# A change to a kernel

A Trainium2 kernel in raw Bass. Each change is traced through the code before it is run; then its result is given, and at the end why.

## The inputs

From the reference program:

~~~python
kernel_name = 'mk_adaln_ffn_d2_seqx_r8_7d9d22'
~~~

The reference program's inputs, by name, type and shape:

~~~text
x: float32 [64, 32, 512]
itok_B_0_7: int32 [64]
itok_B_2182_4065: int32 [64]
itok_B_6_15: int32 [64]
_lenS: int32 [64]
L0_cond_W_sess: float32 [8, 32, 64]
L0_cond_b_sess: float32 [8, 64]
L0_cond_W2: float32 [64, 32]
L0_cond_b2: float32 [32]
L0_ffn_qweight: int32 [64, 512]
L0_ffn_qzeros: int32 [4, 64]
L0_ffn_scales: float16 [4, 512]
L0_ffn_bias: float16 [512]
L1_cond_base_weight: float32 [512, 512]
L1_cond_base_bias: float32 [512]
L1_cond_lora_A_w: float32 [32, 16, 512]
L1_cond_lora_B_w: float32 [32, 512, 16]
L1_ffn_W: float32 [512, 512]
L1_ffn_b: float32 [512]
L1_ffn_A: float32 [512, 32]
L1_ffn_Bmat: float32 [32, 512]
L1_ffn_LiMEs: float32 [8, 32]
~~~

## The kernel

This version passes the check below. Parts that the changes do not touch are left out, as marked.

~~~python
from contextlib import ExitStack
import concourse.bass as bass
from concourse import mybir
F32 = mybir.dt.float32
F32R = mybir.dt.float32r
F16 = mybir.dt.float16
I32 = mybir.dt.int32
ALU = mybir.AluOpType
ACT = mybir.ActivationFunctionType
AX = mybir.AxisListType
P = 128
def adaln_ffn_program(nc, x, sess_ids, seq_lens, lora_ids, chan_counts, W_sess, b_sess, W2, b2,
                      qweight, qzeros, scales, bias16_in, Wb, bb, lora_A, lora_B, W, b, A, Bmat, LiMEs, out):
    NB, C, D = x.shape
    NT = NB * C // P
    BT = P // C
    NS, _, HID = W_sess.shape
    NA, RK, _ = lora_A.shape
    KC = D // P
    R32, NE = A.shape[1], LiMEs.shape[0]
    RH = BT * RK
    NZ = 2 * NE + R32
    ZW = 64
    AZW = RH + ZW
    NX = 2 * KC + 1
    EPS, WEPS = 1e-6, 1e-9
    DEPTH = 3
    x_rows = x.rearrange("b c t -> (b c) t")
    out_rows = out.rearrange("b c t -> (b c) t")
    L_hi_dram = nc.dram_tensor("L_hi_dram", [NA * RK, D], F32).ap()
    L_lo_dram = nc.dram_tensor("L_lo_dram", [NA * RK, D], F32).ap()
    L_z_dram = nc.dram_tensor("L_z_dram", [NA * RK, 2 * ZW], F32).ap()
    with ExitStack() as ctx:
        def sb(name, shape, dt):
            return ctx.enter_context(nc.sbuf_tensor(name, shape, dt))
        def sem(name):
            return ctx.enter_context(nc.semaphore(name))
        x_all = sb("x_all", [P, NT, D], F32)
        xT_all = sb("xT_all", [P, NT, NX, P], F32R)
        ATG = sb("ATG", [P, 2, KC, D], F32R)
        WT = sb("WT", [P, 2, KC, D], F32R)
        Wbs = sb("Wbs", [P, 2, KC, D], F32R)
        xT = sb("xT", [P, 2, NX, P], F32R)
        az = sb("az", [P, 2 * KC * 2 * AZW], F32R)
        gel = sb("gel", [P, 2, D], F32)
        x1s = sb("x1s", [P, 2, D], F32)
        wide = sb("wide", [P, D], F32)
        zlo = sb("zlo", [P, AZW], F32)
        W16 = sb("W16", [P, KC, D], F16)
        c16 = sb("c16", [P, D], F16)
        cT16 = sb("cT16", [P, D], F16)
        f16 = sb("f16", [P, D], F16)
        mask16 = sb("mask16", [P, D], F16)
        iota16 = sb("iota16", [P, D], F16)
        bias16 = sb("bias16", [P, D], F16)
        wsel = sb("wsel", [P, 2, HID], F32)
        wbd = sb("wbd", [P, 2, BT, HID], F32)
        lz = sb("lz", [P, 2, 2 * ZW], F32R)
        cz = sb("cz", [P, NZ], F32)
        zall = sb("zall", [P, NT, NZ], F32)
        Bstk = sb("Bstk", [P, D], F32R)
        Rz = sb("Rz", [P, 2, KC, ZW], F32R)
        ident = sb("ident", [P, P], F32)
        ident16 = sb("ident16", [P, P], F16)
        ids_i = sb("ids_i", [P, 4, NB], I32)
        ids_f = sb("ids_f", [P, 4, NB], F32)
        m32 = sb("m32", [P, BT], F32)
        m16 = sb("m16", [P, 2, BT], F32)
        m4 = sb("m4", [P, 4, BT], F32)
        hmask = sb("hmask", [P, BT, RK], F32)
        blk = sb("blk", [P, NT, NE], F32)
        sel = sb("sel", [P, 5, NT], F32)
        idx_w = sb("idx_w", [P, NT], I32)
        idx_l = sb("idx_l", [P, NT], I32)
        idxw = sb("idxw", [P, 2], I32)
        idxl = sb("idxl", [P, 4], I32)
        pid_i = sb("pid_i", [P, 4], I32)
        pid_f = sb("pid_f", [P, 4], F32)
        mch = sb("mch", [P, NT, BT], F32)
        bsess = sb("bsess", [P, NT * 2], F32)
        W2bd = sb("W2bd", [P, 2, C], F32)
        b2col = sb("b2col", [P, 1], F32)
        fA = sb("fA", [P, KC, R32], F32)
        liT = sb("liT", [R32, NE], F32)
        bb_raw = sb("bb_raw", [P, KC], F32)
        bz = sb("bz", [P, NE], F32)
        hmf = sb("hmf", [P, RH], F32)
        hs = sb("hs", [P, 2, P], F32)
        small = sb("small", [P, 16], F32)
        oddp = sb("oddp", [P, 1], F32)
        W_raw = gel, x1s
        Wb_raw = x_all[:, 4:8, :]
        lA_raw = x_all[:, 8:12, :]
        lB_raw = x_all[:, 12:16, :].rearrange("p s (a j r) -> p (s a) j r", j=KC, r=RK)
        xT_flat = xT_all[:, :, :, :].rearrange("p t k c -> p (t k c)")
        lBs = xT_flat[:, 12 * NX * P:12 * NX * P + 2 * KC * D].rearrange("p (s j n) -> p s j n", s=2, j=KC)
        bbB = xT_flat[:, 11 * NX * P:11 * NX * P + 2 * KC * P].rearrange("p (s j n) -> p s j n", s=2, j=KC)
# ... lines 98 to 110 left out
        L_az = az[:, 0:4 * D].rearrange("p (b s n) -> p b s n", b=2, s=2)
        L_rows = [L_az[:, 0], L_az[:, 1], WT[:, 0, 0:2, :], WT[:, 0, 2:4, :]]
        zp = Wbs[:, 0, :, :].rearrange("p k d -> p (k d)").rearrange("p (t a r) -> p t a r", t=NT, r=R32).bitcast(F32)
        zT = Wbs[:, 1, :, :].rearrange("p k d -> p (k d)").rearrange("p (t c) -> p t c", t=NT)
        BD = gel[:, 0, :]
        zw = gel[:, 1, :].rearrange("p (t r) -> p t r", t=NT)
        rt = x1s[:, :, :].rearrange("p a (b n) -> p (a b) n", n=NT * NE)
        lrow = sb("lrow", [P, R32], F32)
        rowsel = sb("rowsel", [P, 2], F32)
        zsum = sb("zsum", [P, AZW], F32)
        ones2 = hs[0:2, 1, :]
        zTu = lz
        onehot, b_raw = hs[0:NS, 0, 0:NB], hs[0:NS, 1, 0:HID]
        li_raw = hmf[0:NE, 0:R32]
        ps = [ctx.enter_context(nc.psum_tensor(f"ps{i}", [P, D], F32)) for i in range(7)]
        ps_ct = ctx.enter_context(nc.psum_tensor("ps_ct", [P, 2 * D], F16))
        ps_hid, ps_c, ps_f, ps_x, ps_z = ps[0:2], ps[2], ps[3], ps[4], ps[5]
        ps_s = ps[6]
        A_bank = ps_x, ps_z, ps_c, ps_f
        L_bank = ps_z, ps_s, ps_s, ps_s
        G_bank = main_bank = ps[0:4]
        z_banks = ps_x, ps_z
        names_dma = ["ids", "w2", "bsess_in", "W0", "W1", "fA", "li", "q", "qz", "sc", "bias", "lA", "lB", "Wb", "bb",
                     "crow_in", "bz_in", "Bm", "lrow", "x0", "x1", "x2", "x3"]
        dma = {n: sem("dma_" + n) for n in names_dma}
# ... lines 136 to 138 left out
        s_const, s_ids, s_deq, s_setup_ps, s_setup_hi, s_setup_lo = (sem(n) for n in (
            "const_ready", "ids_ready", "dequant_done", "setup_psum", "setup_hi", "setup_lo"))
        s_lB_hi, s_lB_lo, s_Wb_hi, s_Wb_lo = (sem(n) for n in ("lB_hi", "lB_lo", "Wb_hi", "Wb_lo"))
        s_sp, s_sv = sem("small_psum"), sem("small_evac")
        s_chain = sem("dve_chain")
        s_bbB = sem("bbB_ready")
        s_bst = sem("Bmat_split")
        s_pool = sem("pool_chain")
        s_masks, s_zlo, s_zsum = sem("masks_ready"), sem("z_lo_copied"), sem("h_summed")
        s_lzp = sem("L_z_psum")
        s_gate = sem("gather_gate")
        s_wg = [sem("wsel_in0"), sem("wsel_in1")]
        s_lzd = [sem("lz_in0"), sem("lz_in1")]
        s_idxw, s_idxl, s_wbd, s_az = sem("idxw_ready"), sem("idxl_ready"), sem("wbd_ready"), sem("az_ready")
        s_hid, s_gelu, s_cond, s_mask, s_c16, s_ctp, s_cT, s_ffn, s_f16, s_b16, s_x1, s_xTp, s_hi, s_lo = (
            sem(n) for n in ("hid_psum", "gelu_done", "cond_psum", "tmask", "c16_ready", "ct_psum", "cT_ready",
                             "ffn_psum", "f16_ready", "f16_biased", "x1_ready", "x1T_psum", "x1T_hi", "x1T_lo"))
        s_hz, s_hm, s_hh, s_hs, s_hTp, s_hT, s_l48, s_zh = (
            sem(n) for n in ("hz_psum", "h_masked", "h_hi", "hs_ready", "hT_psum", "hT_ready", "z_psum", "z_ready"))
        s_x1st = [sem("x1_stored0"), sem("x1_stored1")]
        s_xTst = [sem("xT_stored0"), sem("xT_stored1")]
# ... lines 160 to 166 left out
        BSESS, LIT, D2, GZ, CZ, CROW = 1, 2, 3, 4, 5, 6
        R_MAX, R_SCALE, R_LOGITS, R_DIFF, R_W, R_WT = 1, 2, 3, 4, 5, 6
        class Step:
            def __init__(self, k, c):
                self.k, self.c = k, c
            def on(self, s):
                return not isinstance(self.k, int) or 0 <= self.c - s < NT
            def tile(self, s, plus=0):
                return 2 * self.k + (self.c - s + plus)
            def half(self, s, plus=0):
                return self.k + ((self.c - s) // 2 + plus)
            def par(self, s):
                return (self.c - s) % 2
            def past(self, s, back):
                return not isinstance(self.k, int) or self.c - s - back >= 0
        FIRST = DEPTH + 2
        LAST = NT - 1
        def run_phase_a(eng, body, after=()):
            after = dict(after)
            for n in range(FIRST):
                body(Step(0, n))
                if n in after:
                    after[n]()
            with eng.Fori(0, (LAST - FIRST) // 2) as k:
                body(Step(k, FIRST))
                body(Step(k, FIRST + 1))
            for n in range(LAST, NT + DEPTH):
                body(Step(0, n))
        def row(v):
            return v.rearrange("(a n) -> a n", a=1)
        @block.sync
        def _(sp):
            def load_x(g):
                sp.dma_start(x_all[:, 4 * g:4 * g + 4, :],
                             x_rows[4 * g * P:4 * (g + 1) * P, :].rearrange("(a p) t -> p a t", p=P)).then_inc(dma[f"x{g}"], 16)
            def load_W(i):
                sp.dma_start(W_raw[i][:, :, :],
                             W[2 * i * P:2 * (i + 1) * P, :].rearrange("(m p) o -> p m o", p=P)).then_inc(dma[f"W{i}"], 16)
            load_W(0)
            for i, ids in ((0, sess_ids), (2, lora_ids)):
                sp.dma_start(ids_i[:, i, :], row(ids).to_broadcast([P, NB])).then_inc(dma["ids"], 16)
            load_W(1)
            sp.dma_start(b_raw, b_sess).then_inc(dma["bsess_in"], 16)
            load_x(0)
            sp.dma_start(Wb_raw, Wb.rearrange("(p j) d -> p j d", j=KC)).then_inc(dma["Wb"], 16)
            sp.dma_start(q_i, qweight.unsqueeze(0).to_broadcast([2, D // 8, D])).then_inc(dma["q"], 16)
            for h in range(2):
                half = slice(64 * h, 64 * h + 64)
                sp.dma_start(qz_i[half, :],
                             qzeros.unsqueeze(1).to_broadcast([KC, P // 8, D // 8])).then_inc(dma["qz"], 16)
                sp.dma_start(scale16[half, :],
                             scales.unsqueeze(1).to_broadcast([KC, P // 8, D])).then_inc(dma["sc"], 16)
            sp.wait_ge(s_idxw, 2)
            sp.dma_start(lA_raw, lora_A.rearrange("a r d -> (a r) d").rearrange("(m p) d -> p m d", p=P)).then_inc(dma["lA"], 16)
            sp.dma_start(bias16[:, :], row(bias16_in).to_broadcast([P, D])).then_inc(dma["bias"], 16)
            sp.dma_start(bb_raw[:, :], bb.rearrange("(p j) -> p j", j=KC)).then_inc(dma["bb"], 16)
            sp.dma_start(lB_raw.rearrange("p a j r -> p a (j r)"),
                         lora_B.rearrange("a (p j) r -> p a (j r)", j=KC)).then_inc(dma["lB"], 16)
            sp.dma_start(bz[:, :], row(b)[:, 0:NE].to_broadcast([P, NE])).then_inc(dma["bz_in"], 16)
            sp.dma_start(lrow[:, :], LiMEs.unsqueeze(0).to_broadcast([P // NE, NE, R32])).then_inc(dma["lrow"], 16)
            sp.wait_ge(s_Wb_lo, KC)
            load_x(1)
            sp.wait_ge(s_setup_ps, 2 * KC)
            load_x(2)
            sp.wait_ge(s_lB_lo, KC)
            load_x(3)
            sp.wait_ge(s_deq, 1)
            sp.dma_start(bm_raw, Bmat.unsqueeze(0).to_broadcast([BT, R32, D])).then_inc(dma["Bm"], 16)
            def stores(n):
                if n.on(2):
                    sp.wait_ge(s_x1, n.tile(2, 1))
                    sp.dma_start(x_all[:, n.tile(2), :], x1s[:, n.par(2), :]).then_inc(s_x1st[n.par(2)], 16)
                if n.on(3):
                    sp.wait_ge(s_hT, n.tile(3, 1))
                    sp.dma_start(xT_all[:, n.tile(3), :, :].bitcast(F32), xT[:, n.par(3), :, :].bitcast(F32)).then_inc(s_xTst[n.par(3)], 16)
            def store_L_z():
                sp.wait_ge(s_Lz, 1)
                sp.dma_start(L_z_dram.rearrange("(m p) w -> p m w", p=P),
                             Lz_st.rearrange("p m s w -> p m (s w)").bitcast(F32)).then_inc(s_Lz_st, 16)
            def store_L(m):
                rows = slice(m * P, (m + 1) * P)
                sp.wait_ge(s_setup_lo, 2 * KC + m + 1)
                sp.dma_start(L_hi_dram[rows, :], L_st[:, m % 2, 0, :].bitcast(F32)).then_inc(s_L_st[m % 2], 16)
                sp.dma_start(L_lo_dram[rows, :], L_st[:, m % 2, 1, :].bitcast(F32)).then_inc(s_L_st[m % 2], 16)
            def store_last_L():
                store_L(3)
                sp.wait_ge(s_bst, 1)
                for m in range(2):
                    sp.wait_ge(s_L_st[m], 32 * KC // 2)
            def two_L():
                store_L(0)
                store_L(1)
                sp.wait_ge(s_Bm_split, 1)
                sp.dma_start(crow, row(b).to_broadcast([P, D])).then_inc(dma["crow_in"], 16)
            run_phase_a(sp, stores, {1: store_L_z, 2: two_L, 3: lambda: store_L(2),
                                     4: store_last_L})
            with sp.Fori(0, NT) as t:
                sp.wait_ge(s_out_r, t + 1)
                sp.dma_start(out_rows[bass.ts(t, P), :], x_all[:, t, :]).then_inc(s_out, 16)
            sp.wait_ge(s_out, 16 * NT)
        @block.gpsimd
        def _(pool):
            count = [0]
            def link(ins):
                count[0] += 1
                ins.then_inc(s_pool, 1)
                pool.wait_ge(s_pool, count[0])
            def band(ap, pattern, width, mult=1, base=0):
                link(nc.gpsimd.affine_select(out=ap, in_=ap, compare_op=ALU.is_ge, fill=0.0, base=base,
                                             pattern=pattern, channel_multiplier=mult))
                link(nc.gpsimd.affine_select(out=ap, in_=ap, compare_op=ALU.is_ge, fill=0.0, base=width - 1 - base,
                                             pattern=[[-s, c] for s, c in pattern], channel_multiplier=-mult))
# ... lines 279 to 284 left out
            band(m32[:, :], [[-C, BT]], C)
            band(m16[:, :, :], [[-P // 2, 2], [-RK, BT]], RK)
            pool.sem_inc(s_masks, 1)
            nc.gpsimd.iota(iota16[:, :], pattern=[[1, D]], base=0, channel_multiplier=0,
                           allow_small_or_imprecise_dtypes=True)
            link(nc.gpsimd.memset(W2bd[:, :, :], 0.0))
            pool.sem_inc(s_masks, 1)
            def late_masks():
                nc.gpsimd.memset(hmask[:, :, :], 1.0)
                nc.gpsimd.memset(blk[:, :, :], 1.0)
                pool.wait_ge(s_sp, BSESS)
                nc.gpsimd.memset(ones2, 1.0)
                link(nc.gpsimd.memset(rowsel[:, :], 1.0))
                band(hmask[:, :, :], [[-C, BT], [0, RK]], C)
                band(blk[:, :, :], [[-NE, NT], [0, NE]], NE)
                band(rowsel[:, :], [[-1, 2]], 1, base=-3 * R32)
                pool.sem_inc(s_masks, 1)
            def pool_lo(dst, src, hi, got, done):
                pool.wait_ge(*got)
                nc.gpsimd.tensor_tensor(dst, src, hi.bitcast(F32), ALU.subtract).then_inc(done, 1)
            def split_Wb():
                for j in range(KC):
                    pool_lo(Wbs[:, 1, j, :], Wb_raw[:, j, :], Wbs[:, 0, j, :], (s_Wb_hi, j + 1), s_Wb_lo)
            def split_lB():
                for j in range(KC):
                    pool_lo(lBs[:, 1, j, :].rearrange("p (a r) -> p a r", r=RK), lB_raw[:, :, j, :],
                            lBs[:, 0, j, :].rearrange("p (a r) -> p a r", r=RK), (s_lB_hi, j + 1), s_lB_lo)
            def gather_w(n, s):
                t, par = n.tile(s), n.par(s)
                if n.past(s, 2):
                    pool.wait_ge(s_wg[par], 16 * n.half(s))
                    pool.wait_ge(s_wbd, n.tile(s, -1))
                nc.gpsimd.tensor_copy(idxw[:, par:par + 1], idx_w[:, bass.ds(t, 1)]).then_inc(s_idxw, 1)
                pool.wait_ge(s_idxw, n.tile(s, 1))
                pool.sem_inc(s_gate, 1)
                nc.gpsimd.indirect_dma_start(
                    wsel[:, par, :], None, W_sess.rearrange("s c h -> (s c) h"),
                    bass.IndirectOffsetOnAxis(idxw[:, par:par + 1], 0)).then_inc(s_wg[par], 16)
            def make_wbd(n, s):
                t, par = n.tile(s), n.par(s)
                pool.wait_ge(s_wg[par], 16 * n.half(s, 1))
                if n.past(s, 2):
                    pool.wait_ge(s_hid, 2 * n.tile(s, -1))
                nc.gpsimd.tensor_tensor(
                    wbd[:, par, :, :], wsel[:, par, :].unsqueeze(1).to_broadcast([P, BT, HID]),
                    mch[:, t, :].unsqueeze(2).to_broadcast([P, BT, HID]), ALU.mult).then_inc(s_wbd, 1)
            def gather_a(n, s):
                t, par = n.tile(s), n.par(s)
                if n.past(s, 2):
                    pool.wait_ge(s_hz, n.tile(s, -1))
                for j in range(BT):
                    a = pool.value_load(ids_i[0:1, 2, bass.ds(4 * t + j, 1)], min_val=0, max_val=NA - 1)
                    last = nc.gpsimd.tensor_copy(
                        azv[:, par, :, :, RK * j:RK * j + RK],
                        ATG[:, :, :, bass.ds(a * RK, RK)].rearrange("p s k w -> p k s w"))
                    if j < BT - 1:
                        last.then_inc(s_pool, 1)
                last.then_inc(s_az, 1)
            def gather_lz(n, s):
                t, par = n.tile(s), n.par(s)
                if n.past(s, 2):
                    pool.wait_ge(s_lzd[par], 16 * n.half(s))
                    pool.wait_ge(s_l48, n.tile(s, -1))
                nc.gpsimd.tensor_copy(idxl[:, par:par + 1], idx_l[:, bass.ds(t, 1)]).then_inc(s_idxl, 1)
                pool.wait_ge(s_idxl, n.tile(s, 1))
                pool.sem_inc(s_gate, 1)
                nc.gpsimd.indirect_dma_start(
                    lz[:, par, :].bitcast(F32), None, L_z_dram,
                    bass.IndirectOffsetOnAxis(idxl[:, par:par + 1], 0)).then_inc(s_lzd[par], 16)
            pool.wait_ge(s_ids, 1)
            gather_w(Step(0, 0), 0)
            gather_w(Step(0, 1), 0)
# ... lines 357 to 383 left out
            def gather_L(t, u, reader=None):
                if reader is not None:
                    pool.wait_ge(s_main, reader)
                nc.gpsimd.tensor_copy(idxl[:, u:u + 1], idx_l[:, bass.ds(t, 1)]).then_inc(s_li, 1)
                pool.wait_ge(s_li, t + 1)
                pool.sem_inc(s_gate, 1)
                nc.gpsimd.indirect_dma_start(L_rows[u][:, 0, :].bitcast(F32), None, L_hi_dram,
                                             bass.IndirectOffsetOnAxis(idxl[:, u:u + 1], 0)).then_inc(s_lhd[u], 16)
                nc.gpsimd.indirect_dma_start(L_rows[u][0:RH, 1, :].bitcast(F32), None, L_lo_dram,
                                             bass.IndirectOffsetOnAxis(idxl[0:RH, u:u + 1], 0)).then_inc(s_lld[u], 16)
# ... lines 394 to 404 left out
        def _(act):
            def copy(dst, src):
                return nc.scalar.activation(dst, src, ACT.Copy)
# ... lines 408 to 416 left out
            def setup_hi(k, dst, src):
                act.wait_ge(s_setup_ps, k + 1)
                copy(dst, src).then_inc(s_setup_hi, 1)
# ... lines 420 to 424 left out
            def split_adapters():
                for j in range(KC):
                    setup_hi(KC + j, ATG[:, 0, j, :], A_bank[j][:, :])
                act.wait_ge(dma["lB"], 16)
                for j in range(KC):
                    copy(lBs[:, 0, j, :].rearrange("p (a r) -> p a r", r=RK), lB_raw[:, :, j, :]).then_inc(s_lB_hi, 1)
            def split_L(m):
                if m >= 2:
                    act.wait_ge(s_L_st[m % 2], 32)
                setup_hi(2 * KC + m, L_st[:, m % 2, 0, :], L_bank[m][:, :])
            def G_hi(k):
                act.wait_ge(s_Gp, k + 1)
                act.wait_ge(s_az, NT)
                copy(ATG[:, 0, k, :], G_bank[k][:, :]).then_inc(s_Ghi, 1)
            def gelu(n, p):
                act.wait_ge(s_hid, 2 * n.tile(0) + p + 1)
                if isinstance(n.k, int) and n.c == 0 and p == 0:
                    act.wait_ge(s_sv, BSESS)
                if n.past(0, 1):
                    act.wait_ge(s_cond, n.tile(0))
                nc.scalar.activation(gel[:, p, :], ps_hid[p][:, :], ACT.Gelu,
                                     bias=bsess[:, bass.ds(2 * n.tile(0) + p, 1)]).then_inc(s_gelu, 1)
            def stages(n):
                if n.on(2):
                    act.wait_ge(s_ffn, n.tile(2, 1))
                    if n.past(2, 1):
                        act.wait_ge(s_x1, n.tile(2))
                    copy(f16[:, :], ps_f[:, :]).then_inc(s_f16, 1)
                if n.on(3):
                    act.wait_ge(s_hz, n.tile(3, 1))
                    if n.past(3, 1):
                        act.wait_ge(s_zsum, n.tile(3))
# ... lines 457 to 459 left out
                if n.on(2):
                    act.wait_ge(s_xTp, n.tile(2, 1))
                    if n.past(2, 2):
                        act.wait_ge(s_xTst[n.par(2)], 16 * n.half(2))
                        act.wait_ge(s_l48, n.tile(2, -1))
# ... lines 465 to 468 left out
                if n.on(3):
                    act.wait_ge(s_hTp, n.tile(3, 1))
# ... lines 471 to 481 left out
            def fetch_x(t, u, reader=None):
                if reader is not None:
                    act.wait_ge(s_main, reader)
                copy(xT[:, u % 2, :, :], xT_all[:, bass.ds(t, 1), :, :].rearrange("p t k c -> p (t k) c").bitcast(F32)).then_inc(s_xc, 1)
            def fetch_z(t, u):
                copy(zTu[:, u % 2, :], zT[:, t, :].bitcast(F32)).then_inc(s_zc, 1)
# ... lines 488 to 505 left out
        def _(dve):
            count = [0]
            def link(ins):
                count[0] += 1
                ins.then_inc(s_chain, 1)
                dve.wait_ge(s_chain, count[0])
            def tt(o, a, bb_, op):
                return nc.vector.tensor_tensor(o, a, bb_, op)
            def ts_(o, a, s1, s2, op0, op1=None):
                return nc.vector.tensor_scalar(o, a, s1, s2, op0, op1) if op1 is not None else \
                    nc.vector.tensor_scalar(o, a, s1, None, op0)
            def stt(o, a, s, c, op0, op1):
                return nc.vector.scalar_tensor_tensor(out=o, in0=a, scalar=s, in1=c, op0=op0, op1=op1)
            def lo_of(dst, src, hi):
                return tt(dst, src, hi.bitcast(F32), ALU.subtract)
# ... lines 521 to 529 left out
            dve.wait_ge(dma["ids"], 64)
            link(nc.vector.tensor_copy(ids_f[:, :, :], ids_i[:, :, :]))
            link(tt(sel_terms, ids_f[:, :, :].rearrange("p i (t j) -> p i t j", j=BT),
                    m4[:, :, :].unsqueeze(2).to_broadcast([P, 4, NT, BT]), ALU.mult))
            link(nc.vector.tensor_reduce(sel[:, 0:4, :], sel_terms, AX.X, ALU.add))
            link(ts_(sel[:, 4, :], sel[:, 0, :], float(C), pid_f[:, 1:2], ALU.mult, ALU.add))
            link(nc.vector.tensor_copy(idx_w[:, :], sel[:, 4, :]))
            link(ts_(sel[:, 4, :], sel[:, 2, :], float(RK), pid_f[:, 2:3], ALU.mult, ALU.add))
            link(nc.vector.tensor_copy(idx_l[:, :], sel[:, 4, :]))
            link(ts_(sel[:, 4, :], sel[:, 3, :], pid_f[:, 1:2], None, ALU.is_gt))
            tt(mch[:, :, :], sel[:, 4, :].unsqueeze(2).to_broadcast([P, NT, BT]),
               m32[:, :].unsqueeze(1).to_broadcast([P, NT, BT]), ALU.mult).then_inc(s_ids, 1)
            ts_(onehot[:, :], ids_f[0:NS, 0, :], pid_f[0:NS, 0:1], None, ALU.is_equal).then_inc(s_ids, 1)
            def setup_lo(k, dst, src, hi, eng_sem=s_setup_lo):
                dve.wait_ge(s_setup_hi, k + 1)
                lo_of(dst, src, hi).then_inc(eng_sem, 1)
            dve.wait_ge(s_sp, 1)
            nc.vector.tensor_copy(bsess[:, :], ps_s[:, 0:2 * NT]).then_inc(s_sv, 1)
            for j in range(KC):
                setup_lo(j, WT[:, 1, j, :], ps[j % 4][:, :], WT[:, 0, j, :])
            dve.wait_ge(s_sp, 2)
            link(nc.vector.tensor_copy(liT[:, :], ps_z[0:R32, 0:NE]))
            nc.vector.tensor_copy(fAT[:, :, :].rearrange("r j p -> r (j p)"), ps_s[0:R32, :]).then_inc(s_sv, 1)
            for part in range(2):
                nc.vector.tensor_copy(Rz[:, part, :, 0:NE], WT[:, part, :, 0:NE].bitcast(F32))
# ... lines 555 to 563 left out
            link(ts_(q_i[64:P, :], q_i[64:P, :], 4, None, ALU.logical_shift_right))
            dve.wait_ge(s_sp, 3)
            d2 = ps_s[:, 0:KC * NE].rearrange("p (j e) -> p j e", e=NE)
            link(nc.vector.tensor_copy(Rz[:, 0, :, NE:2 * NE], d2))
            lo_of(Rz[:, 1, :, NE:2 * NE], d2, Rz[:, 0, :, NE:2 * NE]).then_inc(s_sv, 1)
            dve.wait_ge(dma["sc"], 32)
            link(ts_(q_nib[0], q_i, 0, 15, ALU.logical_shift_right, ALU.bitwise_and))
# ... lines 571 to 579 left out
            def lora_and_G_z():
# ... lines 581 to 584 left out
                link(nc.vector.tensor_copy(bbB[:, 0, :, :], bbw))
                tt(bbB[:, 1, :, :], bbw, bbB[:, 0, :, :].bitcast(F32), ALU.subtract).then_inc(s_bbB, 1)
                dve.wait_ge(s_sp, GZ)
                gz = ps_s[:, 0:KC * ZW].rearrange("p (k w) -> p k w", w=ZW)
                for par in range(2):
# ... lines 590 to 595 left out
            def L_z():
                dve.wait_ge(s_lzp, 1)
                lzp = ps_z[:, 0:KC * ZW].rearrange("p (m w) -> p m w", w=ZW)
                link(nc.vector.tensor_copy(Lz_st[:, :, 0, :], lzp))
                lo_of(Lz_st[:, :, 1, :], lzp, Lz_st[:, :, 0, :]).then_inc(s_Lz, 1)
            def split_L(m):
                if m >= 2:
                    dve.wait_ge(s_L_st[m % 2], 32)
                setup_lo(2 * KC + m, L_st[:, m % 2, 1, :], L_bank[m][:, :], L_st[:, m % 2, 0, :])
            def two_L():
                split_L(0)
                split_L(1)
                dve.wait_ge(s_sp, CZ)
                dve.wait_ge(dma["bz_in"], 16)
                link(nc.vector.tensor_copy(cz[:, :], ps_x[:, 0:NZ]))
                tt(cz[:, 0:NE], cz[:, 0:NE], bz[:, :], ALU.add).then_inc(s_sv, 1)
                dve.wait_ge(dma["Bm"], 16)
                link(ts_(bm_raw[:, :], bm_raw[:, :], 0.5, None, ALU.mult))
                link(nc.vector.tensor_copy(Bstk[:, :], bm_raw[:, :]))
                lo_of(Bstk[P // 2:P, :], bm_raw[P // 2:P, :], Bstk[P // 2:P, :]).then_inc(s_Bm_split, 1)
            def constant_row_and_L():
                dve.wait_ge(s_sp, CROW)
                dve.wait_ge(dma["crow_in"], 16)
                tt(crow, crow, ps_z[:, :], ALU.add).then_inc(s_sv, 1)
                split_L(2)
                dve.wait_ge(s_sv, CROW)
                last = slice(3 * R32, P)
                link(nc.vector.tensor_copy(f32r_row[last, :], crow[last, :]))
                link(lo_of(crow[last, :], crow[last, :], f32r_row[last, :]))
                link(ts_(crow[last, :], crow[last, :], rowsel[last, 1:2], None, ALU.mult))
                stt(Bstk[last, :], f32r_row[last, :].bitcast(F32), rowsel[last, 0:1], crow[last, :],
                    ALU.mult, ALU.add).then_inc(s_bst, 1)
# ... lines 628 to 630 left out
            def G_lo(k):
                dve.wait_ge(s_Ghi, k + 1)
                lo_of(ATG[:, 1, k, :], G_bank[k][:, :], ATG[:, 0, k, :]).then_inc(s_Glo, 1)
            def stages(n):
                if n.on(2):
                    dve.wait_ge(s_f16, n.tile(2, 1))
                    tt(f16[:, :], f16[:, :], bias16[:, :], ALU.add).then_inc(s_b16, 1)
                if n.on(3):
                    if n.past(3, 1):
                        dve.wait_ge(s_zh, n.tile(3))
                    dve.wait_ge(s_zlo, n.tile(3, 1))
                    tt(zsum[:, :], ps_z[:, 0:AZW], zlo[:, :], ALU.add).then_inc(s_zsum, 1)
                if n.on(2):
                    t, par = n.tile(2), n.par(2)
                    dve.wait_ge(s_b16, n.tile(2, 1))
                    if n.past(2, 2):
                        dve.wait_ge(s_x1st[par], 16 * n.half(2))
                        dve.wait_ge(s_xTp, n.tile(2, -1))
                    tt(x1s[:, par, :], x_all[:, t, :], f16[:, :], ALU.add).then_inc(s_x1, 1)
                if n.on(3):
                    dve.wait_ge(s_zsum, n.tile(3, 1))
                    tt(hmf[:, :], zsum[:, 0:RH], hmask[:, :, :].rearrange("p j r -> p (j r)"), ALU.mult).then_inc(s_hm, 1)
                if n.on(1):
                    t = n.tile(1)
                    dve.wait_ge(s_mask, n.tile(1, 1))
                    dve.wait_ge(s_cond, n.tile(1, 1))
                    if n.past(1, 1):
                        dve.wait_ge(s_ctp, t)
                    stt(c16[:, :].rearrange("p (e w) -> p w e", e=8), ps_c[:, :].rearrange("p (w e) -> p w e", e=8),
                        b2col[:, :], mask16[:, :].rearrange("p (w e) -> p w e", e=8), ALU.add, ALU.mult).then_inc(s_c16, 1)
                if n.on(3):
                    dve.wait_ge(s_hm, n.tile(3, 1))
                    if n.past(3, 1):
                        dve.wait_ge(s_hTp, n.tile(3))
                    nc.vector.tensor_copy(hs[:, 0, 0:RH].bitcast(F32R), hmf[:, :]).then_inc(s_hh, 1)
                    dve.wait_ge(s_hh, n.tile(3, 1))
                    tt(hs[:, 0, RH:2 * RH], hmf[:, :], hs[:, 0, 0:RH], ALU.subtract).then_inc(s_hs, 1)
                if n.on(1):
                    t = n.tile(1)
                    dve.wait_ge(s_ctp, n.tile(1, 1))
# ... lines 671 to 673 left out
                if n.on(0):
                    if n.past(0, 1):
                        dve.wait_ge(s_c16, n.tile(0))
                    ts_(mask16[:, :], iota16[:, :], sel[:, 1, bass.ds(n.tile(0), 1)], None, ALU.is_lt).then_inc(s_mask, 1)
                if n.on(2):
                    par = n.par(2)
                    dve.wait_ge(s_hi, n.tile(2, 1))
                    lo_of(xT[:, par, KC:2 * KC, :].rearrange("p k c -> p (k c)"), ps_x[:, :],
                          xT[:, par, 0:KC, :].rearrange("p k c -> p (k c)")).then_inc(s_lo, 1)
                if isinstance(n.k, int) and n.c == NT + 2:
                    G_lo(0)
                    G_lo(1)
                if n.on(3):
                    dve.wait_ge(s_l48, n.tile(3, 1))
                    tt(zall[:, n.tile(3), :], zsum[:, RH:RH + NZ], ps_s[:, P:P + NZ], ALU.add).then_inc(s_zh, 1)
            run_phase_a(dve, stages, {0: lora_and_G_z, 1: L_z, 2: two_L, 3: constant_row_and_L, 4: lambda: split_L(3)})
            dve.wait_ge(s_zh, NT)
            link(tt(zall[:, :, 0:2 * NE], zall[:, :, 0:2 * NE], cz[:, 0:2 * NE].unsqueeze(1).to_broadcast([P, NT, 2 * NE]), ALU.add))
            for par in range(2):
                dve.wait_ge(s_x1st[par], 16 * NT // 2)
            steps = [0]
            def signal(ins):
                steps[0] += 1
                ins.then_inc(s_rv, 1)
                dve.wait_ge(s_rv, steps[0])
            ne3 = [P, NT, NE]
            def v(i):
                return rt[:, i, :].rearrange("p (t e) -> p t e", e=NE)
            def col(i):
                return rt[:, 7, i * NT:(i + 1) * NT]
            def bc(ap):
                return ap.unsqueeze(2).to_broadcast(ne3)
# ... lines 706 to 726 left out
            link(nc.vector.tensor_reduce(col(3), v(2), AX.X, ALU.max))
            link(tt(v(5), v(2), bc(col(3)), ALU.is_equal))
            link(nc.vector.tensor_reduce(col(4), v(5), AX.X, ALU.add))
            link(stt(v(6), v(5), -2.0, v(2), ALU.mult, ALU.add))
            link(nc.vector.tensor_reduce(col(5), v(6), AX.X, ALU.max))
            link(stt(col(6), col(4), 2.0, col(3), ALU.is_ge, ALU.mult))
            link(tt(col(7), col(5), col(6), ALU.max))
            signal(tt(v(4), v(2), bc(col(7)), ALU.subtract))
            dve.wait_ge(dma["lrow"], 16)
            link(tt(BD.rearrange("p (t r) -> p t r", t=NT), blk[:, :, 0:1].to_broadcast([P, NT, R32]),
                    lrow[:, :].unsqueeze(1).to_broadcast([P, NT, R32]), ALU.mult))
            dve.wait_ge(s_ra, 2)
            link(ts_(v(3), v(3), 1.0, None, ALU.add))
            link(nc.vector.reciprocal(v(4), v(3)))
            link(tt(v(2), v(2), v(4), ALU.mult))
            link(nc.vector.tensor_reduce(col(0), v(2), AX.X, ALU.add))
            link(ts_(col(1), col(0), WEPS, None, ALU.add))
            link(nc.vector.reciprocal(col(2), col(1)))
            signal(tt(v(2), v(2), bc(col(2)), ALU.mult))
# ... lines 746 to 752 left out
            for q in range(4):
                tiles = slice(4 * q, 4 * q + 4)
                z4 = zw[:, tiles, :].unsqueeze(2)
                nc.vector.tensor_copy(zp[:, tiles, 0:3:2, :].bitcast(F32R), z4.to_broadcast([P, 4, 2, R32])).then_inc(s_zph, 1)
                dve.wait_ge(s_zph, q + 1)
                tt(zp[:, tiles, 1:2, :].bitcast(F32R), z4, zp[:, tiles, 0:1, :], ALU.subtract).then_inc(s_zs, 1)
            def finish(t, u):
                dve.wait_ge(s_main, t + 1)
                tt(x_all[:, t, :], x_all[:, t, :], main_bank[u][:, :], ALU.add).then_inc(s_out_r, 1)
            with dve.Fori(0, NT // 4) as k:
                for u in range(4):
                    finish(4 * k + u, u)
        @block.tensor
        def _(pe):
            mm = nc.tensor.matmul
            def split_product(dst, lhs, rhs, start=True, stop=True):
                n = 0
                for j in range(KC):
                    for a, c in ((0, 0), (0, 1), (1, 0)):
                        last = mm(dst, lhs(a, j), rhs(c, j), start=start and n == 0, stop=stop and n == 3 * KC - 1)
                        n += 1
                return last
            pe.wait_ge(s_const, 1)
            for i in range(2):
                pe.wait_ge(dma[f"W{i}"], 16)
                for j in range(KC):
# ... lines 779 to 781 left out
                    if i == 1:
                        last.then_inc(s_setup_ps, 1)
            pe.wait_ge(s_ids, 2)
            pe.wait_ge(dma["bsess_in"], 16)
            oh = onehot[:, :].rearrange("s (n a) -> s a n", a=2)
            for a in range(2):
                last = mm(ps_s[HID * a:HID * a + HID, 0:2 * NT], b_raw[:, :], oh[:, a, :], start=True, stop=True)
            last.then_inc(s_sp, 1)
            pe.wait_ge(dma["li"], 16)
            pe.wait_ge(dma["fA"], 16)
            pe.wait_ge(s_sv, BSESS)
            nc.tensor.transpose(ps_z[0:R32, 0:NE], li_raw[:, :], ident[0:NE, 0:NE])
            for j in range(KC):
                last = nc.tensor.transpose(ps_s[0:R32, j * P:(j + 1) * P], fA[:, j, :], ident[:, :])
            last.then_inc(s_sp, 1)
            pe.wait_ge(s_sv, LIT)
            for j in range(KC):
                last = mm(ps_s[:, j * NE:(j + 1) * NE], fAT[:, j, :], liT[:, :], start=j == 0, stop=j == KC - 1,
                          skip_group_check=True)
            last.then_inc(s_sp, 1)
            def lora_and_G_z():
                pe.wait_ge(dma["lA"], 16)
# ... lines 804 to 810 left out
                for k in range(KC):
                    last = split_product(ps_s[:, k * ZW:(k + 1) * ZW], lambda a, j: Wbs[:, a, j, k * P:(k + 1) * P],
                                         lambda a, j: Rz[:, a, j, :])
                last.then_inc(s_sp, 1)
                pe.wait_ge(s_setup_lo, 2 * KC)
            def L_z():
                pe.wait_ge(s_lB_lo, KC)
                for m in range(KC):
                    rows = slice(m * P, (m + 1) * P)
                    last = split_product(ps_z[:, m * ZW:m * ZW + ZW], lambda a, j: lBs[:, a, j, rows], lambda a, j: Rz[:, a, j, :])
                last.then_inc(s_lzp, 1)
            def L(m):
                rows = slice(m * P, (m + 1) * P)
                split_product(L_bank[m][:, :], lambda a, j: lBs[:, a, j, rows],
                              lambda a, j: WT[:, a, j, :]).then_inc(s_setup_ps, 1)
            def two_L():
                pe.wait_ge(s_Lz, 1)
                L(0)
                pe.wait_ge(s_sv, GZ)
                L(1)
                pe.wait_ge(s_bbB, 1)
                pe.wait_ge(s_lo, 1)
                split_product(ps_x[:, 0:ZW], lambda a, j: bbB[:, a, j, :], lambda a, j: Rz[:, a, j, :]).then_inc(s_sp, 1)
                pe.wait_ge(s_sv, CZ)
                pe.wait_ge(s_setup_lo, 2 * KC + 2)
            def constant_row_and_L():
                pe.wait_ge(s_zsum, 1)
                split_product(ps_z[:, :], lambda a, j: bbB[:, a, j, :], lambda a, j: WT[:, a, j, :]).then_inc(s_sp, 1)
                pe.wait_ge(s_zh, 1)
                L(2)
                pe.wait_ge(s_sv, CROW)
            def last_L():
                pe.wait_ge(s_zh, 2)
                L(3)
            pe.wait_ge(dma["x0"], 16)
            def hidden(n, p):
                t = n.tile(0)
                if p == 0:
                    pe.wait_ge(s_wbd, n.tile(0, 1))
                if n.past(0, 1):
                    pe.wait_ge(s_gelu, 2 * t + (p - 1))
                mm(ps_hid[p][:, :], wbd[:, n.par(0), 2 * p:2 * p + 2, :].rearrange("p a h -> p (a h)"),
                   x_all[:, t, :], start=True, stop=True).then_inc(s_hid, 1)
            def G_part(n, at, k, parts):
                if isinstance(n.k, int) and n.c == at:
                    for j in parts:
                        for a, c in ((0, 0), (0, 1), (1, 0)):
                            last = mm(G_bank[k][:, :], Wbs[:, a, j, k * P:(k + 1) * P], WT[:, c, j, :],
                                      start=j == 0 and a == c, stop=j == KC - 1 and a == 1)
                    if KC - 1 in parts:
                        last.then_inc(s_Gp, 1)
            def stages(n):
                if isinstance(n.k, int) and n.c == NT:
                    pe.wait_ge(s_gelu, 2 * NT)
                if isinstance(n.k, int) and n.c == NT + 2:
                    pe.wait_ge(s_c16, NT)
# ... lines 867 to 873 left out
                if n.on(3):
                    t, par = n.tile(3), n.par(3)
                    pe.wait_ge(s_lo, n.tile(3, 1))
                    pe.wait_ge(s_az, n.tile(3, 1))
# ... lines 878 to 887 left out
                if n.on(1):
                    t = n.tile(1)
                    pe.wait_ge(s_gelu, 2 * t + 2)
                    if n.past(1, 1):
                        pe.wait_ge(s_c16, t)
                    for p in range(2):
                        last = mm(ps_c[2 * C * p:2 * C * p + 2 * C, :], W2bd[:, :, :].rearrange("p a s -> p (a s)"),
                                  gel[:, p, :], start=True, stop=True)
                    last.then_inc(s_cond, 1)
                if n.on(0):
                    hidden(n, 0)
                G_part(n, NT, 0, (0,))
                G_part(n, NT + 1, 1, (0, 1, 2))
                if n.on(2):
                    t, par = n.tile(2), n.par(2)
                    pe.wait_ge(s_x1, n.tile(2, 1))
                    if n.past(2, 1):
                        pe.wait_ge(s_lo, t)
                    for k in range(KC):
                        last = nc.tensor.transpose(ps_x[:, k * P:(k + 1) * P], x1s[:, par, k * P:(k + 1) * P], ident[:, :])
                    last.then_inc(s_xTp, 1)
                G_part(n, NT, 0, (1,))
                if n.on(1):
                    t = n.tile(1)
                    pe.wait_ge(s_c16, n.tile(1, 1))
                    if n.past(1, 1):
                        pe.wait_ge(s_cT, t)
                    for c in range(KC):
                        last = nc.tensor.transpose(ps_ct[:, c * P:(c + 1) * P], c16[:, c * P:(c + 1) * P], ident16[:, :])
                    last.then_inc(s_ctp, 1)
                if n.on(0):
                    hidden(n, 1)
                G_part(n, NT, 0, (2,))
                G_part(n, NT + 2, 2, (0, 1, 2))
                if n.on(3):
                    pe.wait_ge(s_hs, n.tile(3, 1))
                    if n.past(3, 1):
                        pe.wait_ge(s_zh, n.tile(3))
                        pe.wait_ge(s_setup_lo, 3 * KC - 1 if isinstance(n.k, int) and n.c == 4 else 3 * KC)
                    nc.tensor.transpose(ps_s[:, 0:P], hs[:, 0, :], ident[:, :]).then_inc(s_hTp, 1)
                G_part(n, NT, 0, (3,))
                G_part(n, NT + 1, 1, (3,))
                G_part(n, NT + 2, 2, (3,))
                if n.on(1):
                    t = n.tile(1)
                    pe.wait_ge(s_cT, n.tile(1, 1))
# ... lines 934 to 938 left out
                if n.on(3):
                    par = n.par(3)
                    pe.wait_ge(s_hT, n.tile(3, 1))
                    pe.wait_ge(s_lzd[par], 16 * n.half(3, 1))
                    for c in range(2):
                        last = mm(ps_s[:, P:P + ZW], xT[:, par, NX - 1, :], lz[:, par, c * ZW:(c + 1) * ZW],
# ... lines 945 to 947 left out
            def main_x(u, operands, chunks=range(KC), wait_G=False):
                for j in chunks:
                    if wait_G:
                        pe.wait_ge(s_Glo, j + 1)
                    for a, c in ((0, 0), (0, 1), (1, 0)):
                        mm(main_bank[u][:, :], operands[:, a * KC + j, :], ATG[:, c, j, :],
                           start=j == 0 and a == c, stop=False)
            def main_L(k, u, operands):
                dst = main_bank[u][:, :]
                pe.wait_ge(s_lhd[u], 16 * k + 16)
                mm(dst, operands[:, NX - 1, :], L_rows[u][:, 0, :], start=False, stop=False)
                pe.wait_ge(s_lld[u], 16 * k + 16)
                mm(dst, operands[0:RH, NX - 1, :], L_rows[u][0:RH, 1, :], start=False, stop=False)
            def main_z(u, zt):
                mm(main_bank[u][:, :], zt, Bstk[:, :], start=False, stop=True).then_inc(s_main, 1)
            pe.wait_ge(s_f16, NT)
            G_part(Step(0, 0), 0, 3, range(KC))
            pe.wait_ge(s_rv, R_MAX)
            mm(ps_s[0:2, 0:P], small[:, 0:2], ident[:, :], start=True, stop=True).then_inc(s_rp, 1)
            for par in range(2):
                pe.wait_ge(s_xTst[par], 16 * 2)
            main_x(0, xT_all[:, 0], (0,), wait_G=True)
            pe.wait_ge(s_rv, R_SCALE)
            mm(ps_s[:, 0:2], ones2, small[0:2, 6:8], start=True, stop=True).then_inc(s_rp, 1)
            main_x(0, xT_all[:, 0], range(1, KC), wait_G=True)
            for u in range(1, 4):
                main_x(u, xT_all[:, u])
# ... lines 975 to 981 left out
            def z_transposes(q):
                pe.wait_ge(s_zs, q + 1)
                if q >= 2:
                    pe.wait_ge(s_zTs, q - 1)
                for i in range(4):
                    last = nc.tensor.transpose(z_banks[q % 2][:, i * P:(i + 1) * P],
                                               zp[:, 4 * q + i, :, :].rearrange("p a r -> p (a r)"), ident[:, :])
                last.then_inc(s_zTp, 1)
# ... lines 990 to 1004 left out
INPUTS = ['x', 'itok_B_0_7', 'itok_B_2182_4065', 'itok_B_6_15', '_lenS',
# ... lines 1006 to 1009 left out
def kernel(**inputs):
# ... lines 1011 to 1015 left out
    for name in INPUTS:
        a = np.ascontiguousarray(inputs[name])
        arrays["in_" + name] = a
        args.append(nc.dram_tensor("in_" + name, a.shape, mybir.dt.from_np(a.dtype), kind="ExternalInput").ap())
    args.append(nc.dram_tensor("out_0", inputs["x"].shape, mybir.dt.float32, kind="ExternalOutput").ap())
# ... lines 1021 to 1023 left out
~~~

## The check

Each version is built for the chip and then run in the instruction-level simulator with its race detector on. The run must end, and the outputs must be finite and agree with the reference within bounds. A version can fail by a data race, a semaphore race, a deadlock, NaN or inf, wrong values, a read of memory that it has not written, or a refusal by the build. The simulator fills memory that was never written with NaN and refuses most reads of bytes that still belong to an earlier tile.

## Change 1, to the kernel above

~~~diff
--- before.py
+++ after.py
@@ -46,6 +46,7 @@
         x1s = sb("x1s", [P, 2, D], F32)
         wide = sb("wide", [P, D], F32)
         zlo = sb("zlo", [P, AZW], F32)
+        zsum = sb("zsum", [P, AZW], F32)
         W16 = sb("W16", [P, KC, D], F16)
         c16 = sb("c16", [P, D], F16)
         cT16 = sb("cT16", [P, D], F16)
@@ -54,7 +55,8 @@
         iota16 = sb("iota16", [P, D], F16)
         bias16 = sb("bias16", [P, D], F16)
         wsel = sb("wsel", [P, 2, HID], F32)
-        wbd = sb("wbd", [P, 2, BT, HID], F32)
+        wbd = sb("wbd", [P, 2, 2, HID], F32)
+        x_next = sb("x_next", [P, D], F32)
         lz = sb("lz", [P, 2, 2 * ZW], F32R)
         cz = sb("cz", [P, NZ], F32)
         zall = sb("zall", [P, NT, NZ], F32)
@@ -68,7 +70,7 @@
         m16 = sb("m16", [P, 2, BT], F32)
         m4 = sb("m4", [P, 4, BT], F32)
         hmask = sb("hmask", [P, BT, RK], F32)
-        blk = sb("blk", [P, NT, NE], F32)
+        blk = sb("blk", [P, NT], F32)
         sel = sb("sel", [P, 5, NT], F32)
         idx_w = sb("idx_w", [P, NT], I32)
         idx_l = sb("idx_l", [P, NT], I32)
@@ -76,7 +78,7 @@
         idxl = sb("idxl", [P, 4], I32)
         pid_i = sb("pid_i", [P, 4], I32)
         pid_f = sb("pid_f", [P, 4], F32)
-        mch = sb("mch", [P, NT, BT], F32)
+        mch = sb("mch", [P, NT, 2], F32)
         bsess = sb("bsess", [P, NT * 2], F32)
         W2bd = sb("W2bd", [P, 2, C], F32)
         b2col = sb("b2col", [P, 1], F32)
@@ -85,7 +87,7 @@
         bb_raw = sb("bb_raw", [P, KC], F32)
         bz = sb("bz", [P, NE], F32)
         hmf = sb("hmf", [P, RH], F32)
-        hs = sb("hs", [P, 2, P], F32)
+        hs = sb("hs", [P, 1, P], F32)
         small = sb("small", [P, 16], F32)
         oddp = sb("oddp", [P, 1], F32)
         W_raw = gel, x1s
@@ -117,10 +119,10 @@
         rt = x1s[:, :, :].rearrange("p a (b n) -> p (a b) n", n=NT * NE)
         lrow = sb("lrow", [P, R32], F32)
         rowsel = sb("rowsel", [P, 2], F32)
-        zsum = sb("zsum", [P, AZW], F32)
-        ones2 = hs[0:2, 1, :]
+        xs = wide, x_next
+        ones2 = zlo[0:2, :]
         zTu = lz
-        onehot, b_raw = hs[0:NS, 0, 0:NB], hs[0:NS, 1, 0:HID]
+        onehot, b_raw = hs[0:NS, 0, 0:NB], zsum[0:NS, 0:HID]
         li_raw = hmf[0:NE, 0:R32]
         ps = [ctx.enter_context(nc.psum_tensor(f"ps{i}", [P, D], F32)) for i in range(7)]
         ps_ct = ctx.enter_context(nc.psum_tensor("ps_ct", [P, 2 * D], F16))
@@ -147,6 +149,7 @@
         s_masks, s_zlo, s_zsum = sem("masks_ready"), sem("z_lo_copied"), sem("h_summed")
         s_lzp = sem("L_z_psum")
         s_gate = sem("gather_gate")
+        s_xs = [sem("x_copied0"), sem("x_copied1")]
         s_wg = [sem("wsel_in0"), sem("wsel_in1")]
         s_lzd = [sem("lz_in0"), sem("lz_in1")]
         s_idxw, s_idxl, s_wbd, s_az = sem("idxw_ready"), sem("idxl_ready"), sem("wbd_ready"), sem("az_ready")
@@ -233,6 +236,13 @@
             sp.wait_ge(s_deq, 1)
             sp.dma_start(bm_raw, Bmat.unsqueeze(0).to_broadcast([BT, R32, D])).then_inc(dma["Bm"], 16)
             def stores(n):
+                if not (isinstance(n.k, int) and (n.c < FIRST - 1 or n.c >= LAST)):
+                    if isinstance(n.k, int):
+                        for g in ("x1", "x2", "x3"):
+                            sp.wait_ge(dma[g], 16)
+                    else:
+                        sp.wait_ge(s_hid, 2 * n.tile(0))
+                    sp.dma_start(xs[n.par(-1)][:, :], x_all[:, n.tile(-1), :]).then_inc(s_xs[n.par(-1)], 16)
                 if n.on(2):
                     sp.wait_ge(s_x1, n.tile(2, 1))
                     sp.dma_start(x_all[:, n.tile(2), :], x1s[:, n.par(2), :]).then_inc(s_x1st[n.par(2)], 16)
@@ -291,12 +301,10 @@
             pool.sem_inc(s_masks, 1)
             def late_masks():
                 nc.gpsimd.memset(hmask[:, :, :], 1.0)
-                nc.gpsimd.memset(blk[:, :, :], 1.0)
-                pool.wait_ge(s_sp, BSESS)
-                nc.gpsimd.memset(ones2, 1.0)
+                nc.gpsimd.memset(blk[:, :], 1.0)
                 link(nc.gpsimd.memset(rowsel[:, :], 1.0))
                 band(hmask[:, :, :], [[-C, BT], [0, RK]], C)
-                band(blk[:, :, :], [[-NE, NT], [0, NE]], NE)
+                band(blk[:, :], [[-NE, NT]], NE)
                 band(rowsel[:, :], [[-1, 2]], 1, base=-3 * R32)
                 pool.sem_inc(s_masks, 1)
             def pool_lo(dst, src, hi, got, done):
@@ -326,8 +334,8 @@
                 if n.past(s, 2):
                     pool.wait_ge(s_hid, 2 * n.tile(s, -1))
                 nc.gpsimd.tensor_tensor(
-                    wbd[:, par, :, :], wsel[:, par, :].unsqueeze(1).to_broadcast([P, BT, HID]),
-                    mch[:, t, :].unsqueeze(2).to_broadcast([P, BT, HID]), ALU.mult).then_inc(s_wbd, 1)
+                    wbd[:, par, :, :], wsel[:, par, :].unsqueeze(1).to_broadcast([P, 2, HID]),
+                    mch[:, t, :].unsqueeze(2).to_broadcast([P, 2, HID]), ALU.mult).then_inc(s_wbd, 1)
             def gather_a(n, s):
                 t, par = n.tile(s), n.par(s)
                 if n.past(s, 2):
@@ -536,9 +544,10 @@
             link(nc.vector.tensor_copy(idx_w[:, :], sel[:, 4, :]))
             link(ts_(sel[:, 4, :], sel[:, 2, :], float(RK), pid_f[:, 2:3], ALU.mult, ALU.add))
             link(nc.vector.tensor_copy(idx_l[:, :], sel[:, 4, :]))
+            link(tt(m32[:, 0:2], m32[:, 0:2], m32[:, 2:4], ALU.add))
             link(ts_(sel[:, 4, :], sel[:, 3, :], pid_f[:, 1:2], None, ALU.is_gt))
-            tt(mch[:, :, :], sel[:, 4, :].unsqueeze(2).to_broadcast([P, NT, BT]),
-               m32[:, :].unsqueeze(1).to_broadcast([P, NT, BT]), ALU.mult).then_inc(s_ids, 1)
+            tt(mch[:, :, :], sel[:, 4, :].unsqueeze(2).to_broadcast([P, NT, 2]),
+               m32[:, 0:2].unsqueeze(1).to_broadcast([P, NT, 2]), ALU.mult).then_inc(s_ids, 1)
             ts_(onehot[:, :], ids_f[0:NS, 0, :], pid_f[0:NS, 0:1], None, ALU.is_equal).then_inc(s_ids, 1)
             def setup_lo(k, dst, src, hi, eng_sem=s_setup_lo):
                 dve.wait_ge(s_setup_hi, k + 1)
@@ -688,6 +697,7 @@
                     tt(zall[:, n.tile(3), :], zsum[:, RH:RH + NZ], ps_s[:, P:P + NZ], ALU.add).then_inc(s_zh, 1)
             run_phase_a(dve, stages, {0: lora_and_G_z, 1: L_z, 2: two_L, 3: constant_row_and_L, 4: lambda: split_L(3)})
             dve.wait_ge(s_zh, NT)
+            link(nc.vector.memset(ones2, 1.0))
             link(tt(zall[:, :, 0:2 * NE], zall[:, :, 0:2 * NE], cz[:, 0:2 * NE].unsqueeze(1).to_broadcast([P, NT, 2 * NE]), ALU.add))
             for par in range(2):
                 dve.wait_ge(s_x1st[par], 16 * NT // 2)
@@ -733,7 +743,7 @@
             link(tt(col(7), col(5), col(6), ALU.max))
             signal(tt(v(4), v(2), bc(col(7)), ALU.subtract))
             dve.wait_ge(dma["lrow"], 16)
-            link(tt(BD.rearrange("p (t r) -> p t r", t=NT), blk[:, :, 0:1].to_broadcast([P, NT, R32]),
+            link(tt(BD.rearrange("p (t r) -> p t r", t=NT), blk[:, :].unsqueeze(2).to_broadcast([P, NT, R32]),
                     lrow[:, :].unsqueeze(1).to_broadcast([P, NT, R32]), ALU.mult))
             dve.wait_ge(s_ra, 2)
             link(ts_(v(3), v(3), 1.0, None, ALU.add))
@@ -843,14 +853,21 @@
                 pe.wait_ge(s_zh, 2)
                 L(3)
             pe.wait_ge(dma["x0"], 16)
-            def hidden(n, p):
+            def hidden(n):
                 t = n.tile(0)
-                if p == 0:
-                    pe.wait_ge(s_wbd, n.tile(0, 1))
-                if n.past(0, 1):
-                    pe.wait_ge(s_gelu, 2 * t + (p - 1))
-                mm(ps_hid[p][:, :], wbd[:, n.par(0), 2 * p:2 * p + 2, :].rearrange("p a h -> p (a h)"),
-                   x_all[:, t, :], start=True, stop=True).then_inc(s_hid, 1)
+                pe.wait_ge(s_wbd, n.tile(0, 1))
+                if isinstance(n.k, int) and n.c < FIRST:
+                    x_now = x_all[:, t, :]
+                else:
+                    first = (FIRST + 1 - n.par(0)) // 2
+                    pe.wait_ge(s_xs[n.par(0)], 16 * n.half(0, 1 - first))
+                    x_now = xs[n.par(0)]
+                for p in range(2):
+                    if n.past(0, 1):
+                        pe.wait_ge(s_gelu, 2 * t + (p - 1))
+                    rows = slice(2 * C * p, 2 * C * p + 2 * C)
+                    mm(ps_hid[p][:, :], wbd[rows, n.par(0), :, :].rearrange("p a h -> p (a h)"),
+                       x_now[rows, :], start=True, stop=True).then_inc(s_hid, 1)
             def G_part(n, at, k, parts):
                 if isinstance(n.k, int) and n.c == at:
                     for j in parts:
@@ -895,7 +912,7 @@
                                   gel[:, p, :], start=True, stop=True)
                     last.then_inc(s_cond, 1)
                 if n.on(0):
-                    hidden(n, 0)
+                    hidden(n)
                 G_part(n, NT, 0, (0,))
                 G_part(n, NT + 1, 1, (0, 1, 2))
                 if n.on(2):
@@ -915,8 +932,6 @@
                     for c in range(KC):
                         last = nc.tensor.transpose(ps_ct[:, c * P:(c + 1) * P], c16[:, c * P:(c + 1) * P], ident16[:, :])
                     last.then_inc(s_ctp, 1)
-                if n.on(0):
-                    hidden(n, 1)
                 G_part(n, NT, 0, (2,))
                 G_part(n, NT + 2, 2, (0, 1, 2))
                 if n.on(3):
~~~

### Trace

1. The diff in order.
 - `zsum` moves earlier in SBUF, same shape. `wbd` shrinks to `[P,2,2,HID]`. `x_next [P,D]` is new. `blk` becomes `[P,NT]`, `mch` `[P,NT,2]`, `hs` `[P,1,P]`.
 - `xs = wide, x_next`; `ones2` moves to `zlo[0:2,:]`; `b_raw` moves to `zsum[0:NS,0:HID]`.
 - `s_xs` is two new semaphores.
 - SP `stores` gains a copy of x tile c+1 into `xs`.
 - Pool `late_masks` loses the `ones2` memset and `wait_ge(s_sp, BSESS)`; `blk` loses a dim.
 - `make_wbd` broadcasts over 2; DVE folds `m32` columns and builds a narrower `mch`.
 - DVE memsets `ones2` after `wait_ge(s_zh, NT)`; the `BD` operand comes from `blk[:, :]`.
 - PE `hidden` does both halves at once with K = 64 rows, reading `xs` from step FIRST on.

2. Sizes. P=128, BT=P//C; `wbd[..2*p:2*p+2]` gives BT=4, C=32. `rt` columns give NT=16; `x_all[:, 12:16]` agrees. D=512, KC=4. HID: `ps_s[HID*a:HID*a+HID]` for a in 0,1 and lhsT of 2·HID columns into 128 partitions give HID=64. RK: RH=BT*RK; `hs[:, 0, RH:2*RH]` fills P, so RH=64, RK=16. ZW=64, AZW=128. FIRST=5, LAST=15. SBUF growth: `x_next` 2048 bytes; `wbd` saves 2·2·64·4=1024; `hs` saves 512; `blk` saves NT·(NE-1)·4; `mch` saves 128. R32=32, and `P // NE` equal to NT gives NE=8, so `blk` saves 448. Net is 2048-2112, a slight shrink. Space does not grow.

3. The math of `hidden`. Previously lhsT was `wbd[:, par, 2p:2p+2, :]` over 128 rows, zero except where row block j = 2p or 2p+1. Now rows 64p..64p+63, column a. `m32[p,j]` is 1 when p lies in 32j..32j+31. The fold gives `m32[:,0]` = blocks 0 and 2, `m32[:,1]` = blocks 1 and 3. For rows 64p.., a=0 selects block 2p and a=1 block 2p+1. This equals the old product. The in-place add has out equal to in0 at identical addresses, linked on both sides. Is `m32` otherwise read afterwards in its old form? `m4`/`sel_terms` use `m4`; printed reads of `m32` are only `mch`. The left-out DVE lines 521–529 come before the fold and the wait on masks lies there; line-by-line content is unseen.

4. Matmul legality. K=64 at start partition 0 or 64, both operands on the same rows, output at partition 0 of all 128. The Trainium skill on TensorE gives the row tile from the operands' start partitions at 0/32/64/96. The two matmuls are different row tiles, p=0 at rows 0–63 and p=1 at 64–127, issued back to back and may overlap. The PSUM skill page says different row tiles may not write one bank at once. They write `ps_hid[0]=ps[0]` and `ps_hid[1]=ps[1]`, two banks of 2 KiB each. Neighbours: before `hidden` the matmuls are `cond`, writing `ps_c=ps[2]`; after are G_parts (K=128) or the transposes to `ps_x`. None shares bank ps[0] or ps[1] directly; G_part 0 writes `ps[0]` at n.c==NT, when `n.on(0)` is false, and then `wait_ge(s_gelu, 2*NT)` stands first. Closed by bank.

5. `hidden` waits. For t≥1, p=0 needs `s_gelu>=2t-1`, p=1 needs `s_gelu>=2t`. Before, hidden(1) came later in the step. Stage 1 in the same step already waits `s_gelu, 2*tile(1)+2 = 2t`, so both are met before. No new cycle from gelu. At t=1, c=1: stage on(1), tile 0, waits `s_gelu>=2`. ACT `gelu(n,0)` needs `s_hid`>=2t+1 and, past step 0, `s_cond>=t`; cond for tile t-1 is issued before hidden in that PE step. Closed.

6. `wbd` reuse. Pool waits `s_hid, 2*tile(s,-1)` for par reuse, that is both matmuls of tile t-2. `s_hid` still rises 2 per tile. `wsel` reuse through `s_wbd` is unchanged.

7. Does the SP copy carry the right indices? `tile(-1)=2k+c+1`, `par(-1)=(c+1)%2`. The condition keeps int steps with 4<=c<15 and all loop steps. Int steps are 0..4 and 15..18, so c=4 alone: copies tile 5 into xs[1], s_xs[1]=16. Loop k=0..4, c=5: tile 6 into xs[0]; c=6: tile 7 into xs[1]. k=4, c=6: tile 15 into xs[1]. c=15 adds none. Tiles 5..15 all covered.

8. Consumer. Condition `isinstance(n.k,int) and n.c<FIRST`: loop or c=15. Loop c=5, k=0: par 1, first=(6-1)//2=2, half(0,1-2)= k + (5//2 - 1)=k+1, wait 16(k+1) on s_xs[1]: at k=0, 16, tile 5. c=6: par 0, first=3, half=k+3-2=k+1: 16, tile 6. c=15: par 1, first 2, half=0+7-1=6, wait 96. s_xs[1] increments: tiles 5,7,9,11,13,15 = 6, so 96. Exact.

9. `xs` overwrite. In the loop SP waits `s_hid >= 2*tile(0)`=2t, all hidden of tiles 0..t-1, then writes tile t+1 into the slot of tile t-1. At c=5,k=0, t=5: s_hid>=10, tile 6 into xs[0]=`wide`. For tile 7: s_hid>=12, tile 5 read. Sound. Is one s_xs semaphore safe with two DMAs in flight? Tile t+1's copy starts after tile t-1's hidden finished, which waited its full count. Closed.

10. Is `wide` free? Apart from the new `xs`, the name `wide` appears only in its allocation among printed lines; aliases sit in omitted lines 98–110. `q_i`, `qz_i`, `scale16`, `q_nib`, `bm_raw`, `crow`, `f32r_row`, `fAT`, `sel_terms`, `L_st`, `Lz_st` are all defined there. `crow` and `bm_raw` are F32 [P,D] views, natural users of `wide`. The SP program issues the copy at c=4 before `store_last_L`, which runs after body(4); tile 5 goes into `x_next`. Tile 6 into `wide` comes at c=5, after `store_last_L` waits `s_bst>=1`. `s_bst` is incremented by the last DVE op reading `crow` and `f32r_row`. The `Bstk` build from `bm_raw` is earlier on DVE with linked waits, and `lo_of(Bstk[P//2:P])` gates the `crow` load through `s_Bm_split`. So a setup user ending by `s_bst` is ordered, and the dequantisation ends before `s_deq`.

11. Race on source. `x_all` tiles 4..15 come from loads x1, x2, x3; at c=4 SP waits all three. Could this deadlock? These loads were issued earlier by SP itself before `run_phase_a`, needing only setup events. No cycle. `x_all[:, t]` is later rewritten at stores with tile(2): tile t-2, and the copy reads t+1. Closed. Tile 4 at c=4 is read directly from `x_all` on PE, whose only printed hidden wait is `dma["x0"]`, covering tiles 0–3. In the old code tiles 4+ also read `x_all` on PE with waits in left-out lines 867–873. The new c=4 read keeps the same position after them; what they hold is unseen.

12. SP ordering in a step. At loop c=5 SP waits `s_hid>=2t`, then copies, then waits s_x1 for tile t-2. PE hidden(t) in step t needs x copy t, issued by SP in step t-1 before stores of t-1. SP step t-1 copy needs s_hid>=2(t-1) and SP's end of step t-2, that is `s_hT>=t-4`, met in PE step t-2. No circle. At c=4, after the copy, SP does stores and `store_last_L`, waiting `s_setup_lo` 2KC+4 and s_bst; PE's L(3) is in the after of c=4, ahead of step 5. Fine.

13. `b_raw` in `zsum`: loaded by SP under `bsess_in`, read by the PE bias matmul. First `zsum` write is DVE tt in stage 3 after `s_zlo`. DVE earlier waited `s_sp>=1`, set by that matmul's last. HID=64 ≤128. PE reads `zsum[0:NS]` and `onehot` `hs[0:NS]`, both starting at 0. Closed.

14. `ones2` in `zlo[0:2,:]`: width 128. `zlo` is written by ACT in stage 3 (lines 457–459), read by DVE into zsum. DVE memset after `s_zh>=NT`: `s_zh` is incremented by DVE after reading zsum, which followed all `zlo` copies (s_zlo). PE reads ones2 after `wait_ge(s_rv, R_SCALE)`, a later DVE signal; the memset is linked. Old lhsT was `hs[0:2,1,:]`, [2,128], same shape. F32 both. Legal. Is `zlo` ever written later? No printed line does.

15. Removed Pool wait `s_sp, BSESS` protected b_raw in hs[:,1]. Did it protect other late_masks? `hmask`, `blk`, `rowsel` are own buffers. `band(blk[:, :], [[-NE,NT]], NE)` tests p-8t in 0..7: correct. `BD` broadcast [P,NT]->[P,NT,R32] matches.

16. `hs[:, 0, :]` transposes remain within the one slot; the omitted code could use `hs[:,1]`, but printed uses are all slot 0.

17. Weighing. All counts, slots and orders close. The riskiest new access is the copy into `wide` at c=5; it follows `sp.wait_ge(s_bst, 1)` and later `sp.wait_ge(s_hid, 2 * n.tile(0))`. What remains is an unseen alias of `wide`. The forecast is a pass.

Verdict before the run: it passes the check (chance of passing: 77 in 100).

### Result

The version passed the check.

## Why change 1 passed

A near version failed with a data race:

~~~text
RaceCondition: Single-core race (core 0)
READ(x_next) without proper synchronization with prior op WRITE(x_next) that updates x_copied1 to 16, but this READ only waited on x_copied1 >= 0. The prior op is SDMA packets on HWDGE queue of SP (qSPDynamicHW) engines 0,1,2,3,4,5,6,7,8,9,10,11,12,13,14,15 (#32 on engine 0).
Prior Instruction I-101 :  SP DMACopy wait:S[dma_x3]>=16 out=[dt.float32@x_next_set:[[512, 128], [1, 512]]] in=[dt.float32@x_all_set+2560:[[8192, 128], [1, 512]]] queue=qSPDynamicHW mode=Copy oob_is_err=True cce_op=AluOpType.bypass single_packet=False ant_dge_precooked=False  update:S[x_copied1]+=16
[cut]
~~~

From that version to this one:

~~~diff
--- before.py
+++ after.py
@@ -860,5 +860,6 @@
                     x_now = x_all[:, t, :]
                 else:
-                    pe.wait_ge(s_xs[n.par(0)], 16 * n.half(0, -1 - (FIRST - 2) // 2))
+                    first = (FIRST + 1 - n.par(0)) // 2
+                    pe.wait_ge(s_xs[n.par(0)], 16 * n.half(0, 1 - first))
                     x_now = xs[n.par(0)]
                 for p in range(2):
~~~

The place most easily broken is the count in `hidden`, where `x_now` switches from `x_all` to `xs`. SP's `stores` first copies at c=4: tile 5 goes to `xs[1]`, which is `x_next`, so `s_xs[1]` becomes 16. With FIRST = 5, the line `first = (FIRST + 1 - n.par(0)) // 2` gives 2 for parity 1 and 3 for parity 0. The wait `16 * n.half(0, 1 - first)` is then 16(k+1) in both loop steps, and 96 at c=15. That equals the six odd copies, tiles 5 to 15.

The near version used `-1 - (FIRST - 2) // 2`, which is -2 for both parities. Parity 0 was right at 16(k+1), but parity 1 waited for only 16k, hence 0 at k=0. The message says this: the READ "only waited on x_copied1 >= 0", against the write of x_next from `x_all_set+2560`, which is 5 × 512, tile 5. The two lines that differ supply the missing 16.

Reuse holds as well. `sp.wait_ge(s_hid, 2 * n.tile(0))` lets tile t+1 overwrite tile t-1 only after both of its matmuls.

The deciding rule comes from the DMA skill page: only the full 16 means that the data landed. The message applies the same test.

The trace in hindsight. The forecast was right. Step 8 decided it, working out `first` for both parities and reaching 16, 16 and 96; steps 7 and 9 supplied the copied tiles and the slot reuse.

Step 10 took the uses of `wide` from aliases whose definitions are left out, calling `crow` and `bm_raw` its natural users. Step 11 placed the old waits for tiles 4 and up in left-out lines, and step 12 placed L(3) after c=4 in the PE program without a printed call. The clean run settles those doubts for the simulator only; no run on a chip is shown.

To carry over. When a double-buffered copy starts part-way through a pipeline, work out the consumer's wait for each parity separately at its first trip, a loop trip and the last, and match each to the number of copies that slot has received.
